# State-space scan block with attention, MLP and routed experts

A Trainium2 kernel in raw Bass, and a series of changes to it. Each change is traced through the code, then its result is given.

The kernel runs four phases on one NeuronCore, sharing the eight-bank PSUM tensor `bank`. `project_phase` projects and convolves the input and writes bf16 step parts and the B and C matrices to DRAM. `scan_phase` runs two teams of four samples through eight turns of 256 units, where tensor broadcasts, scalar makes decays, gpsimd and vector form `kept`, and vector updates `h`. `mix_phase` gates, normalizes and mixes each sample, and `expert_phase` scatters rows to `SLOTS`, runs 23 expert jobs and gathers the results. Counting semaphores, many started with a credit, order the engines inside a phase, and the first two phases end with a semaphore clear and an all-engine barrier.

## The inputs

The reference program's inputs, by name, type and shape:

~~~text
L0_attn_x: float32 [8, 512, 256]
L0_attn_in_proj_w: float32 [1024, 256]
L0_attn_conv_w: float32 [512, 1, 4]
L0_attn_conv_b: float32 [512]
L0_attn_x_proj_w: float32 [257, 512]
L0_attn_dt_proj_w: float32 [512, 1]
L0_attn_dt_proj_b: float32 [512]
L0_attn_A_log: float32 [1, 128]
L0_attn_norm_w: float32 [512]
L0_attn_out_proj_w: float32 [256, 512]
L0_ffn_w1_w: float32 [1024, 256]
L0_ffn_w1_s: float32 [1024]
L0_ffn_w2_w: float32 [1024, 256]
L0_ffn_w2_s: float32 [1024]
L0_ffn_h1_w: float32 [1024, 1024]
L0_ffn_h1_s: float32 [1024]
L0_ffn_h2_w: float32 [1024, 1024]
L0_ffn_h2_s: float32 [1024]
L0_ffn_w3_w: float32 [256, 1024]
L0_ffn_w3_s: float32 [256]
L1_attn_w_qkv: float32 [768, 256]
L1_attn_w_swiglu: float32 [512, 256]
L1_attn_w_out: float32 [256, 256]
L1_ffn_gate_w: float32 [256, 8]
L1_ffn_fc_w: float32 [8, 256, 1024]
L1_ffn_proj_w: float32 [8, 1024, 256]
~~~

## The kernel

This version passes the check below. Parts that the changes do not touch are left out, as marked.

~~~python
from contextlib import ExitStack
import concourse.bass as bass
from concourse import mybir
import numpy as np
F32 = mybir.dt.float32
BF16 = mybir.dt.bfloat16
U32 = mybir.dt.uint32
ALU = mybir.AluOpType
ACT = mybir.ActivationFunctionType
AX = mybir.AxisListType.X
P = 128
BATCH, SEQ, DIM = 8, 512, 256
INNER = 512
STATE = 128
TAPS = 4
HID = 1024
EXPERTS = 8
TT = SEQ // P
KD = DIM // P
KI = INNER // P
KH = HID // P
PARTS = 3
BLK = 32
BANK = 512
NORMS = 3
TILES = BATCH * TT
JOBS = 2 * BATCH + EXPERTS
RUN = JOBS - 1
LN_EPS = 1e-5
RMS_EPS = 1.1920929e-07
FIRST = 1
def hold(eng, passed):
    eng.sem_inc(passed, 1)
def project_phase(nc, bank, d, used):
    with ExitStack() as ctx:
        def sb(name, shape, dt=F32):
            return ctx.enter_context(nc.sbuf_tensor(name, shape, dt))
        counts = []
        def dma_sem(name):
            used.append(nc.alloc_semaphore(name))
            return used[-1]
        def sem(name):
            counts.append(dma_sem(name))
            return counts[-1]
# ... lines 45 to 55 left out
        bc = sb("p_bc", [P, 2, SEQ])
        r = sb("p_r", [P, TT])
        pre = sb("p_pre", [P, TT, INNER])
        mag = sb("p_mag", [P, TT, INNER])
        one = sb("p_one", [P, TT, INNER])
        lnw = sb("p_lnw", [P, TT, INNER])
        val = sb("p_val", [P, 2, TT, INNER])
        rest = sb("p_rest", [P, 2, TT, INNER])
        part = sb("p_part", [P, 2, PARTS, TT, INNER], BF16)
        wx_in = dma_sem("p_wx_in")
        w_in = dma_sem("p_w_in")
        x_in = dma_sem("p_x_in")
        pad0 = sem("p_pad0")
        xi_ps = sem("p_xi_ps")
        xi_cp = sem("p_xi_cp")
        tap = sem("p_tap")
        xc_ok = sem("p_xc_ok")
        bc_ps = sem("p_bc_ps")
        bc_cp = sem("p_bc_cp")
# ... lines 75 to 92 left out
        part_out = dma_sem("p_part_out")
        U0 = 4
        block = ctx.enter_context(nc.Block())
        @block.sync
        def _(sp):
            for q in counts:
                sp.sem_inc(q, FIRST)
            for dst, src in ((wx, "wxT"), (cw, "conv_w"), (cb, "conv_b"), (wbc, "wbcT"),
                             (dtw, "dt_w"), (dtb, "dt_b"), (ident, "ident")):
                sp.dma_start(dst[:], d[src]).then_inc(wx_in if src == "wxT" else w_in, 16)
            with sp.Fori(0, BATCH) as s:
                for c in range(2):
                    sp.wait_ge(bc_cp, FIRST + s * 2 + c + 1)
                    sp.dma_start(d["BC"][s * 2 + c], bc[:, c]).then_inc(bc_out, 16)
                sp.wait_ge(bc_out, 16 * 2 * (s + 1))
                sp.sem_inc(bc_free, 1)
                for v in range(2):
                    for c, ok in enumerate((hi_ok, mid_ok, lo_ok)):
                        sp.wait_ge(ok, FIRST + s * 2 + v + 1)
                        hold(sp, pad0)
                        sp.dma_start(d["STEP_SEQ"][v, c, s], part[:, v, c]).then_inc(part_out, 16)
                sp.wait_ge(part_out, 16 * 2 * PARTS * (s + 1))
                sp.sem_inc(part_free, 1)
        @block.gpsimd
        def _(pool):
            pool.dma_start(xT[:], d["xT"][0]).then_inc(x_in, 16)
            def cut(s):
                for v in range(2):
                    pool.wait_ge(mid_ok, FIRST + (s - 1) * 2 + v + 1)
                    pool.wait_ge(hi_ok, FIRST + s * 2 + v + 1)
                    pool.tensor_tensor(rest[:, v], val[:, v], part[:, v, 0], ALU.subtract).then_inc(rest_ok, 1)
                for v in range(2):
                    pool.wait_ge(mid_ok, FIRST + s * 2 + v + 1)
                    pool.wait_ge(rest_ok, FIRST + s * 2 + v + 1)
                    pool.tensor_tensor(part[:, v, 2], rest[:, v], part[:, v, 1], ALU.subtract).then_inc(lo_ok, 1)
            def load(s):
                pool.wait_ge(xi_ps, FIRST + s * KI)
                pool.dma_start(xT[:], d["xT"][s]).then_inc(x_in, 16)
            load(1)
            with pool.Fori(1, BATCH - 1) as s:
                load(s + 1)
                cut(s - 1)
            cut(BATCH - 2)
            cut(BATCH - 1)
        @block.tensor
        def _(pe):
            pe.wait_ge(wx_in, 16)
            def inner(s):
                pe.wait_ge(x_in, 16 * (s + 1))
                pe.wait_ge(xi_cp, FIRST + s * KI)
                for e in range(KI):
                    for k in range(KD):
                        mm = pe.matmul(bank[:, e], wx[:, k, e * P:(e + 1) * P], xT[:, k],
                                       start=(k == 0), stop=(k == KD - 1))
                    mm.then_inc(xi_ps, 1)
            def products(s):
                pe.wait_ge(val_ok, FIRST + s * 2)
                pe.wait_ge(xc_ok, FIRST + (s + 1) * KI)
                for i in range(TT):
                    for k in range(KI):
                        mm = pe.matmul(bank[:, U0 + 2, i:i + 1], xc[:, k, i * P:(i + 1) * P], wbc[:, k, 0:1],
                                       start=(k == 0), stop=(k == KI - 1))
                mm.then_inc(r_ps, 1)
                for c in range(2):
                    for k in range(KI):
                        mm = pe.matmul(bank[:, U0 + c], wbc[:, k, 1 + c * STATE:1 + (c + 1) * STATE],
                                       xc[:, k], start=(k == 0), stop=(k == KI - 1))
                    mm.then_inc(bc_ps, 1)
                for i in (3, 2, 0, 1):
                    if i < 2:
                        pe.wait_ge(bc_cp, FIRST + s * 2 + i + 1)
                    if i == 2:
                        pe.wait_ge(r_cp, FIRST + s + 1)
                    for k in range(KI):
                        mm = pe.transpose(bank[:, U0 + i, k * P:(k + 1) * P], xc[:, k, i * P:(i + 1) * P],
                                          ident[:])
                mm.then_inc(u_ps, 1)
            inner(0)
            pe.wait_ge(w_in, 16 * 6)
            with pe.Fori(0, BATCH - 1) as s:
                inner(s + 1)
                products(s)
            products(BATCH - 1)
        @block.scalar
        def _(act):
            def inner(s):
                act.wait_ge(pad0, FIRST + 1)
                act.wait_ge(tap, FIRST + s * KI * TAPS)
                for e in range(KI):
                    act.wait_ge(xi_ps, FIRST + s * KI + e + 1)
                    act.activation(xpad[:, e, TAPS - 1:], bank[:, e], ACT.Copy).then_inc(xi_cp, 1)
# ... lines 184 to 217 left out
                first_parts(s - 1)
                b_and_c(s)
                second_parts(s - 1)
            softplus(BATCH - 1)
            first_parts(BATCH - 1)
            second_parts(BATCH - 1)
        @block.vector
        def _(dve):
            dve.memset(xpad[:, :, 0:TAPS - 1], 0.0).then_inc(pad0, 1)
            dve.wait_ge(w_in, 16 * 6)
            dve.wait_ge(pad0, FIRST + 1)
            def taps(s, e):
                if e == 0:
                    dve.wait_ge(xc_ok, FIRST + s * KI)
                dve.wait_ge(xi_cp, FIRST + s * KI + e + 1)
                for t in range(TAPS):
                    if t == 0:
                        dve.tensor_scalar(conv[:, e], xpad[:, e, 0:SEQ], cw[:, e, 0:1], cb[:, e:e + 1],
                                          ALU.mult, ALU.add).then_inc(tap, 1)
                    else:
                        dve.wait_ge(tap, FIRST + (s * KI + e) * TAPS + t)
                        dve.scalar_tensor_tensor(out=conv[:, e], in0=xpad[:, e, t:t + SEQ],
                                                 scalar=cw[:, e, t:t + 1], in1=conv[:, e],
                                                 op0=ALU.mult, op1=ALU.add).then_inc(tap, 1)
# ... lines 242 to 285 left out
LANES = 4
TEAMS = BATCH // LANES
GROUP = 4
CHUNKS = BLK // GROUP
UNITS = LANES * BLK
READS = LANES * CHUNKS
HALVES = 2
TURNS = SEQ // (HALVES * BLK)
POOL_COLS = 352
DT_BANKS, V_BANKS, Y_BANKS = 2, 4, LANES // 2
A_SLOTS = 8
H_SLOTS = 2 * LANES * GROUP
CREDIT = HALVES * UNITS
AHEAD = 2
STORES = Y_BANKS * GROUP
COPY_AT = (12, 19)
STORE_AT = tuple(range(24, 24 + 12 * STORES, 12))
def scan_phase(nc, bank, d, used):
    with ExitStack() as ctx:
        def sb(name, shape, dt=F32):
            return ctx.enter_context(nc.sbuf_tensor(name, shape, dt))
        def sem(name):
            used.append(nc.alloc_semaphore(name))
            return used[-1]
# ... lines 310 to 312 left out
        step = sb("s_step", [P, HALVES, LANES, 2, INNER], BF16)
        bcol = sb("s_bcol", [P, HALVES, LANES, BLK])
        ccol = sb("s_ccol", [P, HALVES, LANES, BLK])
        cdiag = sb("s_cdiag", [P, HALVES, LANES, GROUP, CHUNKS, 32])
        decay = sb("s_decay", [P, A_SLOTS, INNER])
        kept = sb("s_kept", [P, LANES, INNER])
        h = sb("s_h", [P, H_SLOTS, INNER])
        y = sb("s_y", [P, Y_BANKS, INNER])
        w_in = sem("s_w_in")
        rest_zeroed = sem("s_rest_zeroed")
        h_zeroed = sem("s_h_zeroed")
        a_ok = sem("s_a_ok")
        in_blk = [sem(f"s_in_blk{k}") for k in range(HALVES)]
        diag_ok = sem("s_diag_ok")
        dt_ps = sem("s_dt_ps")
        v_ps = sem("s_v_ps")
        decay_ok = sem("s_decay_ok")
        pool_kept = sem("s_pool_kept")
        dve_kept = sem("s_dve_kept")
        h_ok = sem("s_h_ok")
# ... lines 333 to 341 left out
        IN_ONE = LANES * (2 * PARTS + 2) * 16
        def turns(team, it):
            return team * TURNS + it
        @block.sync
        def _(sp):
            sp.dma_start(pick[:], d["pick"]).then_inc(w_in, 16)
            sp.dma_start(a_log[:], d["A_log"]).then_inc(w_in, 16)
            with sp.Fori(0, TEAMS) as team:
                with sp.Fori(0, TURNS) as it:
                    n = turns(team, it)
                    for k in range(HALVES):
                        sp.wait_ge(h_ok, n * (HALVES * UNITS) + CREDIT + (k + 1 - HALVES) * UNITS)
                        hold(sp, sp_passed)
                        sp.wait_ge(diag_ok, n * (HALVES * LANES) + CREDIT + (k + 1 - HALVES) * LANES)
                        hold(sp, sp_passed)
                        for b in range(LANES):
                            s = team * LANES + b
                            for v in range(2):
                                for c in range(PARTS):
                                    sp.dma_start(step[c * BLK:(c + 1) * BLK, k, b, v],
                                                 d["STEP_BLK"][v, c, s * (SEQ // BLK) + it * HALVES + k]
                                                 ).then_inc(in_blk[k], 16)
                            for c, dst in ((0, bcol), (1, ccol)):
                                sp.dma_start(dst[:, k, b],
                                             d["BC"][s * 2 + c, :, bass.ds((it * HALVES + k) * BLK, BLK)]
                                             ).then_inc(in_blk[k], 16)
        @block.tensor
        def _(pe):
            pe.sem_inc(read_ok, CREDIT - LANES)
            pe.wait_ge(w_in, 32)
            pe.wait_ge(rest_zeroed, 2)
            pe.wait_ge(h_zeroed, 1)
            for j in range(Y_BANKS):
                for q in range(GROUP):
                    pe.matmul(bank[q * 32:(q + 1) * 32, Y0 + j], cdiag[:, 0, 0, q, 0], h[:, H_SLOTS - 1],
                              start=True, stop=False)
            def read_out(n, g, b):
                k, c = g // CHUNKS % HALVES, g % CHUNKS
                pe.wait_ge(h_ok, n * (HALVES * UNITS) + CREDIT + (g + 1) * GROUP * LANES - LANES + b + 1)
                if c == 0:
                    pe.wait_ge(diag_ok, (n * HALVES + k) * LANES + CREDIT + b + 1)
                if c == 0 and b % 2 == 0:
                    pe.wait_ge(y_cp, (n * HALVES + k) * Y_BANKS + CREDIT + b // 2 + 1)
                for q in range(GROUP):
                    slot = ((g * GROUP + q) * LANES + b) % H_SLOTS
                    mm = pe.matmul(bank[q * 32:(q + 1) * 32, Y0 + b // 2], cdiag[:, k, b, q, c],
                                   h[:, slot], start=(c == 0 and b % 2 == 0),
                                   stop=(c == CHUNKS - 1 and b % 2 == 1))
                mm.then_inc(read_ok, 1)
            with pe.Fori(0, TEAMS) as team:
                with pe.Fori(0, TURNS) as it:
                    n = turns(team, it)
                    u0 = n * (HALVES * UNITS)
                    def broadcast_dt(u):
                        k, t, b = u // UNITS, u % UNITS // LANES, u % LANES
                        if u % UNITS == 0:
                            pe.wait_ge(in_blk[k], (n + 1) * IN_ONE)
                        pe.wait_ge(decay_ok, u0 + CREDIT + u + 1 - DT_BANKS)
                        pe.matmul(bank[:, DT0 + u % DT_BANKS], pick[:, t], step[:, k, b, 0],
                                  start=True, stop=True).then_inc(dt_ps, 1)
                    for u in range(AHEAD):
                        broadcast_dt(u)
                    for u in range(HALVES * UNITS):
                        k, t, b = u // UNITS, u % UNITS // LANES, u % LANES
                        if u + AHEAD < HALVES * UNITS:
                            broadcast_dt(u + AHEAD)
                        pe.wait_ge(h_ok, u0 + CREDIT + u + 1 - V_BANKS)
                        pe.matmul(bank[:, V0 + u % V_BANKS], pick[:, t], step[:, k, b, 1],
                                  start=True, stop=True).then_inc(v_ps, 1)
                        if b == LANES - 1:
                            g = k * CHUNKS + t // GROUP
                            if g:
                                read_out(n, g - 1, t % GROUP)
                            elif t == 0:
                                for q in range(LANES):
                                    read_out(n, -1, q)
            for b in range(LANES):
                read_out(TEAMS * TURNS, -1, b)
        @block.scalar
        def _(act):
            act.sem_inc(decay_ok, CREDIT)
            act.sem_inc(y_cp, CREDIT)
            act.dma_start(a_neg[:, 0:1], d["A_log"]).then_inc(y_out, 16)
            act.wait_ge(y_out, 16)
            act.wait_ge(w_in, 32)
            act.activation(a_neg[:, 0:1], a_log[:], ACT.Exp).then_inc(a_ok, 1)
            act.wait_ge(a_ok, 1)
            act.activation(a_neg[:, 1:2], a_neg[:, 0:1], ACT.Copy, scale=-1.0).then_inc(a_ok, 1)
            act.wait_ge(a_ok, 2)
            def y_copy(m, j):
                act.wait_ge(read_ok, m * READS + CREDIT - (LANES - 2 * j - 2))
                act.wait_ge(y_out, m * (STORES * 16) + 16)
                act.activation(y[:, j], bank[:, Y0 + j], ACT.Copy).then_inc(y_cp, 1)
            def y_store(m, i):
                j, q = i // GROUP, i % GROUP
                act.wait_ge(y_cp, m * Y_BANKS + CREDIT + j + 1)
                act.dma_start(d["Y_BLK"][m, j, q], y[q * 32:q * 32 + 2 * CHUNKS, j]).then_inc(y_out, 16)
            with act.Fori(0, TEAMS) as team:
                with act.Fori(0, TURNS) as it:
                    n = turns(team, it)
                    u0 = n * (HALVES * UNITS)
                    for u in range(HALVES * UNITS):
                        act.wait_ge(dt_ps, u0 + u + 1)
                        act.wait_ge(pool_kept, u0 + CREDIT + u + 1 - A_SLOTS)
                        act.wait_ge(dve_kept, u0 + CREDIT + u + 1 - A_SLOTS)
                        act.activation(decay[:, u % A_SLOTS], bank[:, DT0 + u % DT_BANKS], ACT.Exp,
                                       scale=a_neg[:, 1:2]).then_inc(decay_ok, 1)
                        k, late = u // UNITS, u % UNITS
                        if late in COPY_AT:
                            y_copy(n * HALVES + k, COPY_AT.index(late))
                        if late in STORE_AT:
                            y_store(n * HALVES + k, STORE_AT.index(late))
            last = TEAMS * TURNS * HALVES
            for j in range(Y_BANKS):
                y_copy(last, j)
            for i in range(STORES):
                y_store(last, i)
            act.wait_ge(y_out, 16 + (last + 1) * STORES * 16)
        def kept_waits(eng, team, u0, u):
            eng.wait_ge(decay_ok, u0 + CREDIT + u + 1)
            eng.wait_ge(h_ok, u0 + CREDIT + u + 1 - LANES)
            if u < LANES:
                eng.wait_ge(h_zero, (team + 1) * LANES)
        @block.gpsimd
        def _(pool):
            pool.memset(step[PARTS * BLK:], 0.0).then_inc(rest_zeroed, 1)
            pool.wait_ge(rest_zeroed, 1)
            pool.memset(cdiag[:], 0.0).then_inc(rest_zeroed, 1)
            for i in range(JOBS * SEQ // (BATCH * SEQ)):
                pool.dma_start(d["SLOTS_FILL"][i], d["x_rows"]).then_inc(filled, 16)
            pool.sem_inc(pool_kept, CREDIT)
            pool.sem_inc(diag_ok, CREDIT)
            with pool.Fori(0, TEAMS) as team:
                with pool.Fori(0, TURNS) as it:
                    n = turns(team, it)
                    u0 = n * (HALVES * UNITS)
                    def diagonals(k):
                        pool.wait_ge(in_blk[k], (n + 1) * IN_ONE)
                        pool.wait_ge(rest_zeroed, 2)
                        pool.wait_ge(read_ok, (n * HALVES + k + 1 - HALVES) * READS + CREDIT)
                        for b in range(LANES):
                            flat = cdiag[:, k, b].rearrange("p q c m -> p q (c m)")
                            first = b % 2 * CHUNKS
                            hold(pool, passed)
                            pool.tensor_copy(flat[:, :, first:first + 33 * (CHUNKS - 1) + 1:33],
                                             ccol[:, k, b].rearrange("p (c q) -> p q c", q=GROUP)
                                             ).then_inc(diag_ok, 1)
                    for u in range(HALVES * UNITS):
                        if u % UNITS == LANES:
                            diagonals(u // UNITS)
                        kept_waits(pool, team, u0, u)
                        pool.tensor_tensor(kept[:, u % LANES, 0:POOL_COLS], decay[:, u % A_SLOTS, 0:POOL_COLS],
                                           h[:, (u - LANES) % H_SLOTS, 0:POOL_COLS], ALU.mult).then_inc(pool_kept, 1)
            pool.wait_ge(filled, 16 * (JOBS * SEQ // (BATCH * SEQ)))
        @block.vector
        def _(dve):
            dve.memset(h[:, H_SLOTS - LANES * GROUP:], 0.0).then_inc(h_zeroed, 1)
            dve.sem_inc(dve_kept, CREDIT)
            dve.sem_inc(h_ok, CREDIT)
            with dve.Fori(0, TEAMS) as team:
                dve.wait_ge(read_ok, team * (TURNS * HALVES * READS) + CREDIT)
                for b in range(LANES):
                    dve.memset(h[:, H_SLOTS - LANES + b], 0.0).then_inc(h_zero, 1)
                with dve.Fori(0, TURNS) as it:
                    n = turns(team, it)
                    u0 = n * (HALVES * UNITS)
                    def keep(u):
                        kept_waits(dve, team, u0, u)
                        dve.tensor_tensor(kept[:, u % LANES, POOL_COLS:], decay[:, u % A_SLOTS, POOL_COLS:],
                                          h[:, (u - LANES) % H_SLOTS, POOL_COLS:], ALU.mult).then_inc(dve_kept, 1)
                    keep(0)
                    for u in range(HALVES * UNITS):
                        k, t, b = u // UNITS, u % UNITS // LANES, u % LANES
                        if u + 1 < HALVES * UNITS:
                            keep(u + 1)
                        dve.wait_ge(pool_kept, u0 + CREDIT + u + 1)
                        dve.wait_ge(dve_kept, u0 + CREDIT + u + 1)
                        dve.wait_ge(v_ps, u0 + u + 1)
                        if u % (GROUP * LANES) == b:
                            dve.wait_ge(read_ok, n * (HALVES * READS) + CREDIT
                                        + (u // (GROUP * LANES) - 2) * LANES + b + 1)
                        if u % UNITS == 0:
                            dve.wait_ge(in_blk[k], (n + 1) * IN_ONE)
                        dve.scalar_tensor_tensor(out=h[:, u % H_SLOTS], in0=bank[:, V0 + u % V_BANKS],
                                                 scalar=bcol[:, k, b, t:t + 1], in1=kept[:, b],
                                                 op0=ALU.mult, op1=ALU.add).then_inc(h_ok, 1)
def mix_phase(nc, bank, d):
    with ExitStack() as ctx:
        def sb(name, shape, dt=F32):
            return ctx.enter_context(nc.sbuf_tensor(name, shape, dt))
        def sem(name):
            return ctx.enter_context(nc.semaphore(name))
# ... lines 534 to 560 left out
        DMA_SEMS = "y_in x_in xT_in out_dma".split()
        COUNTS = """const_ok z_ps z_ok sq rs_ln rs_ok g1 g_ok gT_ps gT_ok o_ps xt_ps xt_a xt_v res_ok
# ... lines 563 to 565 left out
        PER_NORM = "pre st_ok mv_ok ln_l ln_ok lnx".split()
        sems = {n: sem("m_" + n) for n in DMA_SEMS + COUNTS + [n + str(m) for n in PER_NORM for m in range(NORMS)]}
        def S(name, m=""):
            return sems[name + str(m)]
        WEIGHTS = {"gate": ("wz", "norm_w", "ident", "wo"), "mlp_in": ("w1", "w2", "s1", "s2"),
                   "mlp_1": ("h1", "sh1"), "mlp_2": ("h2", "sh2", "w3", "s3"), "attn": ("qkv", "swi", "wout")}
        w_in = {stage: sem("m_w_" + stage) for stage in WEIGHTS}
        def weights_in(eng, stage):
            eng.wait_ge(w_in[stage], 16 * len(WEIGHTS[stage]))
        def gated(s):
            return BATCH if isinstance(s, int) and s == BATCH - 1 else s + 2
        @block.sync
        def _(sp):
            for name, q in sems.items():
                if name not in DMA_SEMS:
                    sp.sem_inc(q, FIRST)
            def load(s):
                sp.wait_ge(S("o_ps"), FIRST + s * TT)
                if s >= 2:
                    sp.wait_ge(S("at_ps"), FIRST + (s - 1) * TT)
                for k in range(P // BLK):
                    sp.dma_start(yt[k * BLK:(k + 1) * BLK], d["Y_SEQ"][s // LANES, s % LANES, k]
                                 ).then_inc(S("y_in"), 16)
                sp.wait_ge(S("lnx", 0), FIRST + s * TT)
                sp.dma_start(xa[:], d["x_tiles"][s]).then_inc(S("x_in"), 16)
            def store(s):
                sp.wait_ge(S("lnx", 2), FIRST + (s + 1) * TT)
                sp.dma_start(d["MIXED"][s], xn2[:]).then_inc(S("out_dma"), 16)
                sp.wait_ge(S("out_dma"), 16 * (s + 1))
                sp.sem_inc(S("out_ok"), 1)
            for k in WEIGHTS["gate"]:
                sp.dma_start(w[k][:], d[k]).then_inc(w_in["gate"], 16)
            load(0)
            load(1)
            for s in range(BATCH):
                if s + 2 < BATCH:
                    load(s + 2)
                store(s)
        @block.gpsimd
        def _(pool):
            pool.memset(eps_ln, LN_EPS).then_inc(S("const_ok"), 1)
            pool.memset(eps_rms, RMS_EPS).then_inc(S("const_ok"), 1)
            pool.dma_start(xT[:], d["xT"][0]).then_inc(S("xT_in"), 16)
            for stage in list(WEIGHTS)[1:]:
                for k in WEIGHTS[stage]:
                    pool.dma_start(w[k][:], d[k]).then_inc(w_in[stage], 16)
            def keep(s):
                pool.wait_ge(S("lnx", 0), FIRST + (s + 1) * TT)
                pool.wait_ge(S("pre", 1), FIRST + s * TT)
                hold(pool, S("passed"))
                pool.tensor_copy(res[:], xn1[:]).then_inc(S("res_ok"), 1)
            with pool.Fori(0, BATCH - 1) as s:
                pool.wait_ge(S("z_ps"), FIRST + (s + 1) * TT)
                pool.dma_start(xT[:], d["xT"][s + 1]).then_inc(S("xT_in"), 16)
                keep(s)
            keep(BATCH - 1)
        @block.tensor
        def _(pe):
            def product(dst, lhs, rhs, n):
                for k in range(n):
                    mm = pe.matmul(dst, lhs(k), rhs(k), start=(k == 0), stop=(k == n - 1))
                return mm
            def half(first, i):
                return bank[:, first + i // 2, i % 2 * DIM:(i % 2 + 1) * DIM]
            def turn(src, ready, s, first):
                for i in range(TT):
                    pe.wait_ge(ready, FIRST + s * TT + i + 1)
# ... lines 633 to 774 left out
        def _(act):
            act.wait_ge(S("const_ok"), FIRST + 2)
            def inverse_root(dst, src, scale, eps, ln_sem, ok_sem, n):
                act.activation(dst, src, ACT.Ln, bias=eps, scale=scale).then_inc(ln_sem, 1)
                act.wait_ge(ln_sem, FIRST + n + 1)
                act.activation(dst, dst, ACT.Exp, scale=-0.5).then_inc(ok_sem, 1)
            def norm(s, m):
                act.wait_ge(S("mv_ok", m), FIRST + (s + 1) * TT)
                inverse_root(rstd[:, m], mv[:, m, :, 1], 1.0, eps_ln, S("ln_l", m), S("ln_ok", m), s)
            def mean_square(s):
                act.wait_ge(S("y_in"), 16 * (P // BLK) * (s + 1))
                for i in range(TT):
                    act.activation(gT[:, i], yt[:, i], ACT.Square, accum_out=sm[:, i:i + 1]).then_inc(S("sq"), 1)
# ... lines 788 to 820 left out
            def mean_square_x(s):
                act.wait_ge(S("o_ps"), FIRST + gated(s) * TT)
                for i in range(TT):
                    act.wait_ge(S("lnx", 1), FIRST + s * TT + i + 1)
                    act.activation(u[:, i, 0:DIM], x2[:, i], ACT.Square, accum_out=sm[:, 8 + i:9 + i]
                                   ).then_inc(S("xsq"), 1)
# ... lines 827 to 898 left out
        def _(dve):
            def statistics(s, m, src):
                for i in range(TT):
                    dve.wait_ge(S("pre", m), FIRST + s * TT + i + 1)
                    dve.bn_stats(st[:, m, i], src[:, i]).then_inc(S("st_ok", m), 1)
                for i in range(TT):
                    dve.wait_ge(S("st_ok", m), FIRST + s * TT + i + 1)
                    hold(dve, S("passed"))
                    dve.bn_aggr(mv[:, m, i], st[:, m, i]).then_inc(S("mv_ok", m), 1)
            def normed(s, m, src, dst):
                dve.wait_ge(S("mv_ok", m), FIRST + (s + 1) * TT)
                dve.wait_ge(S("ln_ok", m), FIRST + s + 1)
                for i in range(TT):
                    dve.tensor_scalar(dst[:, i], src[:, i], mv[:, m, i, 0:1], rstd[:, m, i:i + 1],
                                      ALU.subtract, ALU.mult).then_inc(S("lnx", m), 1)
            def gate(s):
                weights_in(dve, "gate")
                dve.wait_ge(S("rs_ok"), FIRST + s + 1)
                for i in range(TT):
                    dve.wait_ge(S("z_ok"), FIRST + s * TT + i + 1)
                    dve.scalar_tensor_tensor(out=yt[:, i], in0=yt[:, i], scalar=sm[:, 4 + i:5 + i], in1=sz[:, i],
                                             op0=ALU.mult, op1=ALU.mult).then_inc(S("g1"), 1)
                for i in range(TT):
                    dve.wait_ge(S("g1"), FIRST + s * TT + i + 1)
                    dve.tensor_tensor(yt[:, i], yt[:, i], w["norm_w"][:], ALU.mult).then_inc(S("g_ok"), 1)
            def add_gated(s):
                dve.wait_ge(S("x_in"), 16 * (s + 1))
                for i in range(TT):
                    dve.wait_ge(S("o_ps"), FIRST + s * TT + (i | 1) + 1)
                    dve.tensor_tensor(xa[:, i], xa[:, i], bank[:, S0 + i // 2, i % 2 * DIM:(i % 2 + 1) * DIM],
                                      ALU.add).then_inc(S("pre", 0), 1)
                statistics(s, 0, xa)
                dve.wait_ge(S("res_ok"), FIRST + s)
                normed(s, 0, xa, xn1)
            def normed_out(s):
                dve.wait_ge(S("xt_ps"), FIRST + s + 1)
                dve.tensor_copy(cT1[:, 1], bank[:, S0 + 3]).then_inc(S("xt_v"), 1)
            def hidden(s, j):
                if j == 0:
                    weights_in(dve, "mlp_in")
                dve.wait_ge(S("silu_ok"), FIRST + s * KH + j + 1)
                dve.wait_ge(S("up_ps"), FIRST + s * KH + j + 1)
                dve.scalar_tensor_tensor(out=ma[:, j], in0=bank[:, 2 + j % 2], scalar=w["s2"][:, j:j + 1],
                                         in1=mb[:, j], op0=ALU.mult, op1=ALU.mult).then_inc(S("hid_ok"), 1)
            def add_mlp(s):
                weights_in(dve, "mlp_2")
                dve.wait_ge(S("lnx", 2), FIRST + s * TT)
                for i in range(TT):
                    dve.wait_ge(S("w3_ps"), FIRST + s * TT + (i | 1) + 1)
                    dve.tensor_tensor(x2[:, i], bank[:, i // 2, i % 2 * DIM:(i % 2 + 1) * DIM], w["s3"][:],
                                      ALU.mult).then_inc(S("w3_s"), 1)
                dve.wait_ge(S("res_ok"), FIRST + s + 1)
                for i in range(TT):
                    dve.wait_ge(S("w3_s"), FIRST + s * TT + i + 1)
                    dve.tensor_tensor(x2[:, i], x2[:, i], res[:, i], ALU.add).then_inc(S("pre", 1), 1)
                statistics(s, 1, x2)
            def to_unit(s):
                dve.wait_ge(S("xrs_ok"), FIRST + s + 1)
                dve.wait_ge(S("lnx", 1), FIRST + (s + 1) * TT)
                dve.wait_ge(S("out_ok"), FIRST + s)
                for i in range(TT):
# ... lines 960 to 972 left out
            def attend(s):
                kv, one = (lambda c: u[:, 4 + c]), (lambda c: u[:, 6 + c])
                cw, ckv = (lambda c: qk[:, c]), (lambda c: qk[:, 2 + c])
                for c in range(KD):
                    n = s * KD + c + 1
                    dve.wait_ge(S("ew_ok"), FIRST + n)
                    dve.wait_ge(S("v_ps"), FIRST + n)
                    dve.tensor_tensor(kv(c), u[:, c], bank[:, S0 + 2 + c], ALU.mult).then_inc(S("kv_ok"), 1)
                    dve.memset(one(c), 1.0).then_inc(S("one_ok"), 1)
# ... lines 982 to 1049 left out
LEAD = 4
def expert_phase(nc, bank, d, out):
    with ExitStack() as ctx:
        def sb(name, shape, dt=F32):
            return ctx.enter_context(nc.sbuf_tensor(name, shape, dt))
        def sem(name):
            return ctx.enter_context(nc.semaphore(name))
# ... lines 1057 to 1106 left out
        NW = len(names)
# ... lines 1108 to 1110 left out
        def _(sp):
            for k in names:
                sp.dma_start(w[k][:], d[k]).then_inc(w_in, 16)
            for s in range(BATCH):
                sp.dma_start(x[:, s * TT:(s + 1) * TT], d["MIXED"][s]).then_inc(x_in[s], 16)
            sp.sem_inc(made_free, LEAD)
            sp.dma_start(made[:, 0, 0, 0:1], d["pcol"]).then_inc(made_out, 16)
            sp.wait_ge(scattered, 16 * 2 * TILES)
            for j in range(2):
                sp.dma_start(xs[:, j], d["SLOT_TILES"][j]).then_inc(xs_in[j], 16)
            def store(j, slot_):
                sp.wait_ge(made_ok, LEAD + 2 * (j + 1))
                hold(sp, sp_passed)
                sp.wait_ge(made_out, 16 * (j + 1))
                sp.sem_inc(made_free, 1)
                sp.dma_start(d["EXPERT_OUT_TILES"][j], made[:, slot_]).then_inc(made_out, 16)
            with sp.Fori(0, (RUN - 1) // 2) as it:
                for r in range(2):
                    j = it * 2 + r
                    sp.wait_ge(T_ps, LEAD + j + 1)
                    hold(sp, sp_passed)
                    sp.dma_start(xs[:, r], d["SLOT_TILES"][j + 2]).then_inc(xs_in[r], 16)
                    store(j, r)
            store(RUN - 1, (RUN - 1) % 2)
            sp.wait_ge(made_out, 16 * (RUN + 1))
            sp.sem_inc(all_out, 1)
            for s in range(BATCH):
                sp.wait_ge(y_ok, (s + 1) * TT)
                sp.dma_start(out[s], got[:, 0, s * TT:(s + 1) * TT]).then_inc(out_dma, 16)
            sp.wait_ge(out_dma, 16 * BATCH)
        @block.gpsimd
        def _(pool):
            pool.memset(eps[:], LN_EPS).then_inc(eps_ok, 1)
            def fetch(j):
                if j >= 2:
                    pool.wait_ge(up_ps, LEAD + (j - 1) * KH)
                pool.indirect_dma_start(fc[:, j % 2], None, d["FC_ROWS"],
                                        bass.IndirectOffsetOnAxis(ap=rows[:, j:j + 1], axis=0)).then_inc(fc_in[j % 2], 16)
                if j >= 2:
                    pool.wait_ge(down_ps, LEAD + (j - 1) * 2)
                pool.indirect_dma_start(pj[:, j % 2], None, d["PJ_ROWS"],
                                        bass.IndirectOffsetOnAxis(ap=rows[:, j:j + 1], axis=0)).then_inc(pj_in[j % 2], 16)
            pool.wait_ge(rows_ok, 1)
            for j in range(2):
                fetch(j)
            for s in range(BATCH):
                pool.wait_ge(x_in[s], 16)
            pool.wait_ge(slot_ok, 1)
            for c in range(TILES):
                for k in range(2):
                    pool.indirect_dma_start(d["SLOTS"], bass.IndirectOffsetOnAxis(ap=slot[:, k, c:c + 1], axis=0),
                                            x[:, c], None).then_inc(scattered, 16)
            for j in range(2, RUN):
                fetch(j)
            pool.wait_ge(all_out, 1)
            for c in range(TILES):
                for k in range(2):
                    pool.indirect_dma_start(got[:, k, c], None, d["EXPERT_OUT"],
                                            bass.IndirectOffsetOnAxis(ap=slot[:, k, c:c + 1], axis=0)
                                            ).then_inc(got_in[c // TT], 16)
# ... lines 1171 to 1245 left out
        def _(act):
            for q in (T_a, up_ok):
                act.sem_inc(q, LEAD)
            for s in range(BATCH):
                act.wait_ge(turn_ps, s + 1)
                if s >= 2:
                    act.wait_ge(lg_ps, s - 1)
                act.activation(cT[:, s % 2, 0], bank[:, s % 2 * KD], ACT.Copy).then_inc(turn_a, 1)
            act.wait_ge(shifted, 1)
            act.activation(ex[:], ex[:], ACT.Exp).then_inc(ex_ok, 1)
            act.wait_ge(lg_ps, BATCH)
            def turned(j):
                act.wait_ge(T_ps, LEAD + j + 1)
                act.activation(cT[:, 0, 0], bank[:, T0], ACT.Copy).then_inc(T_a, 1)
            def gelu(j, r):
                act.wait_ge(down_ps, LEAD + 2 * (j - 1))
                for m in range(KH):
                    act.wait_ge(up_ps, LEAD + j * KH + m + 1)
                    act.activation(hid[:, r, m], bank[:, m % 4], ACT.Gelu).then_inc(up_ok, 1)
            turned(0)
            gelu(0, 0)
            turned(1)
            with act.Fori(0, (RUN - 1) // 2) as it:
                for r in range(2):
                    gelu(it * 2 + 1 + r, (r + 1) % 2)
                    turned(it * 2 + 2 + r)
            act.wait_ge(eps_ok, 1)
            for s in range(BATCH):
                tiles = slice(s * TT, (s + 1) * TT)
                act.wait_ge(mv_ok, (s + 1) * TT)
                act.activation(rstd[:, tiles], mv[:, tiles, 1], ACT.Ln, bias=eps[:, 0:1]).then_inc(ln_l, 1)
                act.wait_ge(ln_l, s + 1)
                act.activation(rstd[:, tiles], rstd[:, tiles], ACT.Exp, scale=-0.5).then_inc(ln_ok, 1)
        @block.vector
        def _(dve):
# ... lines 1281 to 1303 left out
            dve.wait_ge(atf_ok, 1)
            dve.wait_ge(w_in, 16 * NW)
            lane = w["lane"][:].rearrange("p (c e) -> p c e", e=EXPERTS)
            for k in range(2):
                dve.tensor_tensor(pick[:, k], lane, atf[:, :, k:k + 1].broadcast_to(per_expert), ALU.is_equal
                                  ).then_inc(pick_ok, 1)
            dve.wait_ge(pick_ok, 2)
            dve.tensor_tensor(both[:], pick[:, 0], pick[:, 1], ALU.add).then_inc(both_ok, 1)
            dve.wait_ge(cnt_ps, 2)
            tiles, running, earlier = count[:, 0], count[:, 1], count[:, 2]
# ... lines 1314 to 1348 left out
            for k in range(2):
                dve.tensor_tensor(placed[:, k], pick[:, k], place[:], ALU.mult).then_inc(placed_ok, 1)
            dve.wait_ge(placed_ok, 2)
            dve.tensor_reduce(slotf[:], placed[:], AX, ALU.add).then_inc(slotf_ok, 1)
# ... lines 1353 to 1400 left out
def block_kernel(nc, d, out):
    with ExitStack() as ctx:
        bank = ctx.enter_context(nc.psum_tensor("bank", [P, 8, BANK], F32))
        step = nc.dram_tensor("step_parts", (2 * PARTS * BATCH * SEQ, INNER), BF16, kind="Internal").ap()
        bcm = nc.dram_tensor("b_and_c", (BATCH * 2 * STATE, SEQ), F32, kind="Internal").ap()
        y = nc.dram_tensor("y_scan", (LANES * BLK + BATCH * SEQ, INNER), F32, kind="Internal").ap()
# ... lines 1407 to 1409 left out
        d["BC"] = bcm.rearrange("(n p) t -> n p t", p=P)
        d["Y_BLK"] = y.rearrange("(m j r q) d -> m j q r d", j=Y_BANKS, r=2 * CHUNKS, q=GROUP)
        d["Y_SEQ"] = y[LANES * BLK:].rearrange("(g i k b r) d -> g b k r i d", g=TEAMS, k=P // BLK,
                                               b=LANES, r=BLK)
        mixed = nc.dram_tensor("mixed", (BATCH, P, TT, DIM), F32, kind="Internal").ap()
        slots = nc.dram_tensor("slots", (JOBS * SEQ, DIM), F32, kind="Internal").ap()
        outs = nc.dram_tensor("expert_out", (RUN * SEQ, DIM), F32, kind="Internal").ap()
        d["MIXED"] = mixed
        d["SLOTS"], d["EXPERT_OUT"] = slots, outs
        d["SLOTS_FILL"] = slots.rearrange("(n r) d -> n r d", r=BATCH * SEQ)
        d["x_rows"] = d["x_tiles"].rearrange("s p i d -> (s p i) d")
        d["SLOT_TILES"] = slots.rearrange("(j i p) d -> j p i d", i=TT, p=P)
        d["EXPERT_OUT_TILES"] = outs.rearrange("(j i p) d -> j p i d", i=TT, p=P)
        d["FC_ROWS"] = d["fc"].rearrange("e p k h -> (e p) (k h)")
        d["PJ_ROWS"] = d["pj"].rearrange("e p k h -> (e p) (k h)")
        for phase in (project_phase, scan_phase):
            used = []
            phase(nc, bank, d, used)
            nc.clear_and_free_semaphores(used)
            nc.all_engine_barrier()
        mix_phase(nc, bank, d)
        expert_phase(nc, bank, d, out)
def kernel(**inputs):
# ... lines 1433 to 1435 left out
    def tall(a):
        return a.reshape(a.shape[0] // P, P, -1).transpose(1, 0, 2)
    def row(a):
        return np.broadcast_to(a.reshape(1, -1), (P, a.size))
# ... lines 1440 to 1448 left out
    arrays = {
# ... lines 1450 to 1464 left out
        "lane": row(np.tile(np.arange(EXPERTS, dtype=np.float32), TILES)),
        "before": np.triu(np.ones((P, P), np.float32), 1), "ones": np.ones((P, P), np.float32),
        "fresh": row(np.tile((np.arange(TILES) > 0).astype(np.float32), EXPERTS)),
# ... lines 1468 to 1472 left out
    for k, a in arrays.items():
        a = np.ascontiguousarray(a)
        feed[f"in_{k}"] = a
        d[k] = nc.dram_tensor(f"in_{k}", a.shape, mybir.dt.from_np(a.dtype), kind="ExternalInput").ap()
    out = nc.dram_tensor("out", (BATCH, P, TT, DIM), F32, kind="ExternalOutput").ap()
# ... lines 1478 to 1481 left out
~~~

## The check

Each version is built for the chip and then run in the instruction-level simulator with its race detector on. The run must end, and the outputs must be finite and agree with the reference within bounds. A version can fail by a data race (a PSUM bank conflict among them), a semaphore race, a deadlock, NaN or inf, wrong values, a read of memory that it has not written, or a refusal by the build. The simulator fills memory that was never written with NaN and refuses most reads of bytes that still belong to an earlier tile.

## Change 1, to the kernel above

~~~diff
--- before.py
+++ after.py
@@ -62,7 +62,6 @@
         val = sb("p_val", [P, 2, TT, INNER])
         rest = sb("p_rest", [P, 2, TT, INNER])
         part = sb("p_part", [P, 2, PARTS, TT, INNER], BF16)
-        wx_in = dma_sem("p_wx_in")
         w_in = dma_sem("p_w_in")
         x_in = dma_sem("p_x_in")
         pad0 = sem("p_pad0")
@@ -99,7 +98,7 @@
                 sp.sem_inc(q, FIRST)
             for dst, src in ((wx, "wxT"), (cw, "conv_w"), (cb, "conv_b"), (wbc, "wbcT"),
                              (dtw, "dt_w"), (dtb, "dt_b"), (ident, "ident")):
-                sp.dma_start(dst[:], d[src]).then_inc(wx_in if src == "wxT" else w_in, 16)
+                sp.dma_start(dst[:], d[src]).then_inc(w_in, 16)
             with sp.Fori(0, BATCH) as s:
                 for c in range(2):
                     sp.wait_ge(bc_cp, FIRST + s * 2 + c + 1)
@@ -136,7 +135,7 @@
             cut(BATCH - 1)
         @block.tensor
         def _(pe):
-            pe.wait_ge(wx_in, 16)
+            pe.wait_ge(w_in, 16 * 7)
             def inner(s):
                 pe.wait_ge(x_in, 16 * (s + 1))
                 pe.wait_ge(xi_cp, FIRST + s * KI)
@@ -296,7 +295,6 @@
 A_SLOTS = 8
 H_SLOTS = 2 * LANES * GROUP
 CREDIT = HALVES * UNITS
-AHEAD = 2
 STORES = Y_BANKS * GROUP
 COPY_AT = (12, 19)
 STORE_AT = tuple(range(24, 24 + 12 * STORES, 12))
@@ -319,8 +317,7 @@
         h = sb("s_h", [P, H_SLOTS, INNER])
         y = sb("s_y", [P, Y_BANKS, INNER])
         w_in = sem("s_w_in")
-        rest_zeroed = sem("s_rest_zeroed")
-        h_zeroed = sem("s_h_zeroed")
+        zeroed = sem("s_zeroed")
         a_ok = sem("s_a_ok")
         in_blk = [sem(f"s_in_blk{k}") for k in range(HALVES)]
         diag_ok = sem("s_diag_ok")
@@ -369,11 +366,10 @@
         def _(pe):
             pe.sem_inc(read_ok, CREDIT - LANES)
             pe.wait_ge(w_in, 32)
-            pe.wait_ge(rest_zeroed, 2)
-            pe.wait_ge(h_zeroed, 1)
+            pe.wait_ge(zeroed, 3)
             for j in range(Y_BANKS):
                 for q in range(GROUP):
-                    pe.matmul(bank[q * 32:(q + 1) * 32, Y0 + j], cdiag[:, 0, 0, q, 0], h[:, H_SLOTS - 1],
+                    pe.matmul(bank[q * 32:(q + 1) * 32, Y0 + j], cdiag[:, 0, 0, q, 0], h[:, 0],
                               start=True, stop=False)
             def read_out(n, g, b):
                 k, c = g // CHUNKS % HALVES, g % CHUNKS
@@ -392,29 +388,23 @@
                 with pe.Fori(0, TURNS) as it:
                     n = turns(team, it)
                     u0 = n * (HALVES * UNITS)
-                    def broadcast_dt(u):
-                        k, t, b = u // UNITS, u % UNITS // LANES, u % LANES
-                        if u % UNITS == 0:
-                            pe.wait_ge(in_blk[k], (n + 1) * IN_ONE)
-                        pe.wait_ge(decay_ok, u0 + CREDIT + u + 1 - DT_BANKS)
-                        pe.matmul(bank[:, DT0 + u % DT_BANKS], pick[:, t], step[:, k, b, 0],
-                                  start=True, stop=True).then_inc(dt_ps, 1)
-                    for u in range(AHEAD):
-                        broadcast_dt(u)
-                    for u in range(HALVES * UNITS):
-                        k, t, b = u // UNITS, u % UNITS // LANES, u % LANES
-                        if u + AHEAD < HALVES * UNITS:
-                            broadcast_dt(u + AHEAD)
-                        pe.wait_ge(h_ok, u0 + CREDIT + u + 1 - V_BANKS)
-                        pe.matmul(bank[:, V0 + u % V_BANKS], pick[:, t], step[:, k, b, 1],
-                                  start=True, stop=True).then_inc(v_ps, 1)
-                        if b == LANES - 1:
+                    for k in range(HALVES):
+                        pe.wait_ge(in_blk[k], (n + 1) * IN_ONE)
+                        for t in range(BLK):
+                            for b in range(LANES):
+                                u = k * UNITS + LANES * t + b
+                                pe.wait_ge(decay_ok, u0 + CREDIT + u + 1 - DT_BANKS)
+                                pe.matmul(bank[:, DT0 + u % DT_BANKS], pick[:, t], step[:, k, b, 0],
+                                          start=True, stop=True).then_inc(dt_ps, 1)
+                                pe.wait_ge(h_ok, u0 + CREDIT + u + 1 - V_BANKS)
+                                pe.matmul(bank[:, V0 + u % V_BANKS], pick[:, t], step[:, k, b, 1],
+                                          start=True, stop=True).then_inc(v_ps, 1)
                             g = k * CHUNKS + t // GROUP
                             if g:
                                 read_out(n, g - 1, t % GROUP)
                             elif t == 0:
-                                for q in range(LANES):
-                                    read_out(n, -1, q)
+                                for b in range(LANES):
+                                    read_out(n, -1, b)
             for b in range(LANES):
                 read_out(TEAMS * TURNS, -1, b)
         @block.scalar
@@ -464,9 +454,7 @@
                 eng.wait_ge(h_zero, (team + 1) * LANES)
         @block.gpsimd
         def _(pool):
-            pool.memset(step[PARTS * BLK:], 0.0).then_inc(rest_zeroed, 1)
-            pool.wait_ge(rest_zeroed, 1)
-            pool.memset(cdiag[:], 0.0).then_inc(rest_zeroed, 1)
+            pool.memset(step[PARTS * BLK:], 0.0).then_inc(zeroed, 1)
             for i in range(JOBS * SEQ // (BATCH * SEQ)):
                 pool.dma_start(d["SLOTS_FILL"][i], d["x_rows"]).then_inc(filled, 16)
             pool.sem_inc(pool_kept, CREDIT)
@@ -477,7 +465,7 @@
                     u0 = n * (HALVES * UNITS)
                     def diagonals(k):
                         pool.wait_ge(in_blk[k], (n + 1) * IN_ONE)
-                        pool.wait_ge(rest_zeroed, 2)
+                        pool.wait_ge(zeroed, 3)
                         pool.wait_ge(read_ok, (n * HALVES + k + 1 - HALVES) * READS + CREDIT)
                         for b in range(LANES):
                             flat = cdiag[:, k, b].rearrange("p q c m -> p q (c m)")
@@ -495,7 +483,8 @@
             pool.wait_ge(filled, 16 * (JOBS * SEQ // (BATCH * SEQ)))
         @block.vector
         def _(dve):
-            dve.memset(h[:, H_SLOTS - LANES * GROUP:], 0.0).then_inc(h_zeroed, 1)
+            dve.memset(cdiag[:], 0.0).then_inc(zeroed, 1)
+            dve.memset(h[:], 0.0).then_inc(zeroed, 1)
             dve.sem_inc(dve_kept, CREDIT)
             dve.sem_inc(h_ok, CREDIT)
             with dve.Fori(0, TEAMS) as team:
~~~

The change counts all seven projection weight loads on `w_in`, merges the scan's zeroing semaphores into `zeroed` with `cdiag` and all of `h` cleared on the vector engine, and drops the `broadcast_dt` lookahead. Two things are to be checked: whether three increments of `zeroed` order every memset before its readers, and whether each engine's `w_in` threshold implies that the weights it reads have landed.

`zeroed` gets three increments: gpsimd's memset of `step[PARTS * BLK:]` and the vector engine's memsets of `cdiag` and `h`. Three is the whole total, so a wait for 3 needs all of them. The tensor engine waits for it before its first matmul on `cdiag` and `h[:, 0]`, and gpsimd waits in `diagonals` before writing `cdiag`. The vector engine's later memset of `h` waits for `read_ok` at 256; the tensor engine sets 252, and the last four come from `read_out` calls behind its own `zeroed` wait. This place holds.

On `w_in` seven loads add 16 each, 112 in all. The tensor engine asks for 112 first, so its later `16 * 6` is already met. The vector engine still has `dve.wait_ge(w_in, 16 * 6)` with nothing before it that implies 112. Any six of seven loads give 96, and DMAs need not complete in issue order, so two sets of increments can meet that wait: a semaphore race.

On a chip the printed reads of `cw` and `cb` in `taps` would still be covered, since `xi_cp` follows matmuls issued after 112.

Verdict: it fails with a semaphore race.

Result: the version failed with a semaphore race.

~~~text
SemaphoreRace: DVE (I-519) waits for semaphore $100 p_w_in >= 96, which can be met by SP (I-76) (incremented it to 16), SP (I-77) (incremented it to 32), SP (I-78) (incremented it to 48), SP (I-79) (incremented it to 64), SP (I-80) (incremented it to 80), SP (I-81) (incremented it to 96) and also by SP (I-77) (incremented it to 32), SP (I-78) (incremented it to 48), SP (I-79) (incremented it to 64), SP (I-80) (incremented it to 80), SP (I-81) (incremented it to 96), SP (I-82) (incremented it to 112): on hardware the wait may pass after either.
~~~

## Change 2, to the kernel above

~~~diff
--- before.py
+++ after.py
@@ -62,7 +62,6 @@
         val = sb("p_val", [P, 2, TT, INNER])
         rest = sb("p_rest", [P, 2, TT, INNER])
         part = sb("p_part", [P, 2, PARTS, TT, INNER], BF16)
-        wx_in = dma_sem("p_wx_in")
         w_in = dma_sem("p_w_in")
         x_in = dma_sem("p_x_in")
         pad0 = sem("p_pad0")
@@ -99,7 +98,7 @@
                 sp.sem_inc(q, FIRST)
             for dst, src in ((wx, "wxT"), (cw, "conv_w"), (cb, "conv_b"), (wbc, "wbcT"),
                              (dtw, "dt_w"), (dtb, "dt_b"), (ident, "ident")):
-                sp.dma_start(dst[:], d[src]).then_inc(wx_in if src == "wxT" else w_in, 16)
+                sp.dma_start(dst[:], d[src]).then_inc(w_in, 16)
             with sp.Fori(0, BATCH) as s:
                 for c in range(2):
                     sp.wait_ge(bc_cp, FIRST + s * 2 + c + 1)
@@ -136,7 +135,7 @@
             cut(BATCH - 1)
         @block.tensor
         def _(pe):
-            pe.wait_ge(wx_in, 16)
+            pe.wait_ge(w_in, 16 * 7)
             def inner(s):
                 pe.wait_ge(x_in, 16 * (s + 1))
                 pe.wait_ge(xi_cp, FIRST + s * KI)
@@ -168,7 +167,6 @@
                                           ident[:])
                 mm.then_inc(u_ps, 1)
             inner(0)
-            pe.wait_ge(w_in, 16 * 6)
             with pe.Fori(0, BATCH - 1) as s:
                 inner(s + 1)
                 products(s)
@@ -224,7 +222,7 @@
         @block.vector
         def _(dve):
             dve.memset(xpad[:, :, 0:TAPS - 1], 0.0).then_inc(pad0, 1)
-            dve.wait_ge(w_in, 16 * 6)
+            dve.wait_ge(w_in, 16 * 7)
             dve.wait_ge(pad0, FIRST + 1)
             def taps(s, e):
                 if e == 0:
@@ -319,8 +317,7 @@
         h = sb("s_h", [P, H_SLOTS, INNER])
         y = sb("s_y", [P, Y_BANKS, INNER])
         w_in = sem("s_w_in")
-        rest_zeroed = sem("s_rest_zeroed")
-        h_zeroed = sem("s_h_zeroed")
+        zeroed = sem("s_zeroed")
         a_ok = sem("s_a_ok")
         in_blk = [sem(f"s_in_blk{k}") for k in range(HALVES)]
         diag_ok = sem("s_diag_ok")
@@ -369,11 +366,10 @@
         def _(pe):
             pe.sem_inc(read_ok, CREDIT - LANES)
             pe.wait_ge(w_in, 32)
-            pe.wait_ge(rest_zeroed, 2)
-            pe.wait_ge(h_zeroed, 1)
+            pe.wait_ge(zeroed, 3)
             for j in range(Y_BANKS):
                 for q in range(GROUP):
-                    pe.matmul(bank[q * 32:(q + 1) * 32, Y0 + j], cdiag[:, 0, 0, q, 0], h[:, H_SLOTS - 1],
+                    pe.matmul(bank[q * 32:(q + 1) * 32, Y0 + j], cdiag[:, 0, 0, q, 0], h[:, 0],
                               start=True, stop=False)
             def read_out(n, g, b):
                 k, c = g // CHUNKS % HALVES, g % CHUNKS
@@ -464,9 +460,7 @@
                 eng.wait_ge(h_zero, (team + 1) * LANES)
         @block.gpsimd
         def _(pool):
-            pool.memset(step[PARTS * BLK:], 0.0).then_inc(rest_zeroed, 1)
-            pool.wait_ge(rest_zeroed, 1)
-            pool.memset(cdiag[:], 0.0).then_inc(rest_zeroed, 1)
+            pool.memset(step[PARTS * BLK:], 0.0).then_inc(zeroed, 1)
             for i in range(JOBS * SEQ // (BATCH * SEQ)):
                 pool.dma_start(d["SLOTS_FILL"][i], d["x_rows"]).then_inc(filled, 16)
             pool.sem_inc(pool_kept, CREDIT)
@@ -477,7 +471,7 @@
                     u0 = n * (HALVES * UNITS)
                     def diagonals(k):
                         pool.wait_ge(in_blk[k], (n + 1) * IN_ONE)
-                        pool.wait_ge(rest_zeroed, 2)
+                        pool.wait_ge(zeroed, 3)
                         pool.wait_ge(read_ok, (n * HALVES + k + 1 - HALVES) * READS + CREDIT)
                         for b in range(LANES):
                             flat = cdiag[:, k, b].rearrange("p q c m -> p q (c m)")
@@ -495,7 +489,8 @@
             pool.wait_ge(filled, 16 * (JOBS * SEQ // (BATCH * SEQ)))
         @block.vector
         def _(dve):
-            dve.memset(h[:, H_SLOTS - LANES * GROUP:], 0.0).then_inc(h_zeroed, 1)
+            dve.memset(cdiag[:], 0.0).then_inc(zeroed, 1)
+            dve.memset(h[:], 0.0).then_inc(zeroed, 1)
             dve.sem_inc(dve_kept, CREDIT)
             dve.sem_inc(h_ok, CREDIT)
             with dve.Fori(0, TEAMS) as team:
~~~

The change counts all seven projection weight loads on `w_in` with waits for `16 * 7`, and merges the scan's zeroing semaphores into `zeroed`, with `cdiag` and all of `h` cleared on the vector engine. Two things are to be checked: whether every reader of the weights is ordered after its load through `w_in`, and whether `zeroed` at three orders all the memsets before later accesses to `step`, `cdiag` and `h`.

Seven loads add 16 each to `w_in`, and the two printed waits ask for 16 * 7 = 112, the whole total. No smaller set of loads reaches it, whatever order they complete in. The tensor engine waits at the top of its block, ahead of `wx` in `inner` and of `wbc` and `ident` in `products`, so the removed second wait asked for nothing more. The vector engine waits before `taps` reads `cw` and `cb`. The scalar engine's copies in `inner` wait for `xi_ps`, which past `FIRST` only matmuls behind 112 raise. The sync engine issues all seven before any wait, so 112 is always reached.

`zeroed` gets one increment from gpsimd's memset of `step` and two from the vector engine's memsets of `cdiag` and `h`, none behind a wait, so 3 means all three. The tensor engine's first reads and gpsimd's writes in `diagonals` stand behind it. The vector engine rewrites slots of `h` only after `read_ok` reaches 256: the tensor engine grants 252, and four `read_out` calls behind `zeroed` add the rest. Gpsimd reads `h` only after `h_zero`. Both places hold.

Verdict: it passes the check.

Result: the version passed the check.

## Change 3, on top of change 2

~~~diff
--- before.py
+++ after.py
@@ -294,7 +294,6 @@
 A_SLOTS = 8
 H_SLOTS = 2 * LANES * GROUP
 CREDIT = HALVES * UNITS
-AHEAD = 2
 STORES = Y_BANKS * GROUP
 COPY_AT = (12, 19)
 STORE_AT = tuple(range(24, 24 + 12 * STORES, 12))
@@ -388,29 +387,23 @@
                 with pe.Fori(0, TURNS) as it:
                     n = turns(team, it)
                     u0 = n * (HALVES * UNITS)
-                    def broadcast_dt(u):
-                        k, t, b = u // UNITS, u % UNITS // LANES, u % LANES
-                        if u % UNITS == 0:
-                            pe.wait_ge(in_blk[k], (n + 1) * IN_ONE)
-                        pe.wait_ge(decay_ok, u0 + CREDIT + u + 1 - DT_BANKS)
-                        pe.matmul(bank[:, DT0 + u % DT_BANKS], pick[:, t], step[:, k, b, 0],
-                                  start=True, stop=True).then_inc(dt_ps, 1)
-                    for u in range(AHEAD):
-                        broadcast_dt(u)
-                    for u in range(HALVES * UNITS):
-                        k, t, b = u // UNITS, u % UNITS // LANES, u % LANES
-                        if u + AHEAD < HALVES * UNITS:
-                            broadcast_dt(u + AHEAD)
-                        pe.wait_ge(h_ok, u0 + CREDIT + u + 1 - V_BANKS)
-                        pe.matmul(bank[:, V0 + u % V_BANKS], pick[:, t], step[:, k, b, 1],
-                                  start=True, stop=True).then_inc(v_ps, 1)
-                        if b == LANES - 1:
+                    for k in range(HALVES):
+                        pe.wait_ge(in_blk[k], (n + 1) * IN_ONE)
+                        for t in range(BLK):
+                            for b in range(LANES):
+                                u = k * UNITS + LANES * t + b
+                                pe.wait_ge(decay_ok, u0 + CREDIT + u + 1 - DT_BANKS)
+                                pe.matmul(bank[:, DT0 + u % DT_BANKS], pick[:, t], step[:, k, b, 0],
+                                          start=True, stop=True).then_inc(dt_ps, 1)
+                                pe.wait_ge(h_ok, u0 + CREDIT + u + 1 - V_BANKS)
+                                pe.matmul(bank[:, V0 + u % V_BANKS], pick[:, t], step[:, k, b, 1],
+                                          start=True, stop=True).then_inc(v_ps, 1)
                             g = k * CHUNKS + t // GROUP
                             if g:
                                 read_out(n, g - 1, t % GROUP)
                             elif t == 0:
-                                for q in range(LANES):
-                                    read_out(n, -1, q)
+                                for b in range(LANES):
+                                    read_out(n, -1, b)
             for b in range(LANES):
                 read_out(TEAMS * TURNS, -1, b)
         @block.scalar
@@ -919,7 +912,7 @@
             def add_gated(s):
                 dve.wait_ge(S("x_in"), 16 * (s + 1))
                 for i in range(TT):
-                    dve.wait_ge(S("o_ps"), FIRST + s * TT + (i | 1) + 1)
+                    dve.wait_ge(S("o_ps"), FIRST + s * TT + i + 1)
                     dve.tensor_tensor(xa[:, i], xa[:, i], bank[:, S0 + i // 2, i % 2 * DIM:(i % 2 + 1) * DIM],
                                       ALU.add).then_inc(S("pre", 0), 1)
                 statistics(s, 0, xa)
~~~

The change issues each unit's dt and v matmuls together without the `broadcast_dt` lookahead, and makes `add_gated` wait on `o_ps` for tile `i` alone rather than for its pair. Two things are to be checked: whether the new matmul order lets the waits on `decay_ok` and `h_ok` always be met, and whether `add_gated` reads a bank of `bank` only when the tensor engine is not writing it.

In the new order dt `u` waits for decay u - 2 and v `u` for h u - 4. Decay `u` needs dt `u` and the kept products of u - 8. The vector engine issues `keep(u + 1)` before h `u`, which asks for dt u + 1, and that needs decay u - 1 and, being issued behind v `u`, h u - 4. `read_out(n, g - 1, b)` waits for unit 16g - 4 + b, while dt and v up to 16g + 3 are already issued. No wait points forward, so the scan advances.

`add_gated` reads `bank[:, S0 + i // 2, i % 2 * DIM:(i % 2 + 1) * DIM]`: with `DIM` 256, tiles 0 and 1 are the two halves of one 2 KiB bank. For `s` 0 and `i` 0 the wait is now `o_ps` at 2, one tile above `FIRST`. The tensor engine can be writing tile 1 into the other half. It cannot be held back for the read of tile 0, since the version it starts from made that read wait for tile 1.

Disjoint columns do not help. The skill's PSUM page says two engines on one bank and quadrant collide whichever bytes they touch. Nothing orders the vector read against the tensor write.

Verdict: it fails with a data race.

Result: the version failed with a data race.

~~~text
PsumBankConflict: PSUM bank conflict (core 0): DVE READ(bank) and the earlier PE WRITE(bank) both use PSUM bank 4, partitions 0-31, and nothing orders them: the earlier instruction is PE instruction #12728 and engine DVE is only synchronized with PE instructions through #12724. Two engines may not access one 2048-byte PSUM bank within the same 32-partition quadrant at the same time, reads included and whether or not their bytes overlap (here partitions 0-127 on PE and 0-127 on DVE): the bank is one single-ported RAM per partition and the hardware does not arbitrate. On trn2 the NEFF runs to completion and NRT reports TRAINIUM_NC_ERROR_TYPE_PSUM_COLLISION (NRT_EXEC_COMPLETED_WITH_ERR, code 1004), a colliding read can return corrupted data and a colliding Activation or DVE write is mostly dropped; measured for every pairing of a PE write, an Activation read or write and a DVE read or write in one block, clean across quadrants and across banks. Order the two with a semaphore wait, or put them on different banks. (neuron-cc's scheduler fences such pairs, in a pass concourse does not run; Tile serializes the accesses to each PSUM bank.)
[cut]
~~~

## Change 4, to the kernel above

This one passes the check and is taken as given; later changes start from it.

~~~diff
--- before.py
+++ after.py
@@ -492,7 +492,6 @@
                         kept_waits(pool, team, u0, u)
                         pool.tensor_tensor(kept[:, u % LANES, 0:POOL_COLS], decay[:, u % A_SLOTS, 0:POOL_COLS],
                                            h[:, (u - LANES) % H_SLOTS, 0:POOL_COLS], ALU.mult).then_inc(pool_kept, 1)
-            pool.wait_ge(filled, 16 * (JOBS * SEQ // (BATCH * SEQ)))
         @block.vector
         def _(dve):
             dve.memset(h[:, H_SLOTS - LANES * GROUP:], 0.0).then_inc(h_zeroed, 1)
~~~

## Change 5, on top of change 4

~~~diff
--- before.py
+++ after.py
@@ -1415,8 +1415,8 @@
         outs = nc.dram_tensor("expert_out", (RUN * SEQ, DIM), F32, kind="Internal").ap()
         d["MIXED"] = mixed
         d["SLOTS"], d["EXPERT_OUT"] = slots, outs
-        d["SLOTS_FILL"] = slots.rearrange("(n r) d -> n r d", r=BATCH * SEQ)
-        d["x_rows"] = d["x_tiles"].rearrange("s p i d -> (s p i) d")
+        d["SLOTS_FILL"] = slots.rearrange("(n r) d -> n r d", n=TEAMS * TURNS)
+        d["x_rows"] = d["x_tiles"].rearrange("s p i d -> (s p i) d")[0:JOBS * SEQ // (TEAMS * TURNS)]
         d["SLOT_TILES"] = slots.rearrange("(j i p) d -> j p i d", i=TT, p=P)
         d["EXPERT_OUT_TILES"] = outs.rearrange("(j i p) d -> j p i d", i=TT, p=P)
         d["FC_ROWS"] = d["fc"].rearrange("e p k h -> (e p) (k h)")
~~~

The change divides `SLOTS_FILL` into `TEAMS * TURNS` pieces and cuts `x_rows` to the length of one piece, leaving gpsimd's fill loop as it was. Two things are to be checked: whether each fill is ordered before the scatter into the same rows of `SLOTS`, and whether the loop's DMAs and the scatter together write every row that is read through `SLOT_TILES`.

Gpsimd issues the fills at the start of `scan_phase`. The scatter comes in `expert_phase`, behind `pool.wait_ge(x_in[s], 16)` for all eight loads of `MIXED`. The version it starts from has no wait on `filled`, and the change alters nothing in that order. It is not what decides: the count of rows below is the same whichever lands first.

`slots` has `JOBS * SEQ` = 24 * 512 = 12288 rows. A piece is now 12288 / 16 = 768 rows, and `x_rows` is cut to 768. The loop still runs `JOBS * SEQ // (BATCH * SEQ)` = 12288 // 4096 = 3 times, so it fills rows 0 to 2303. The scatter writes `TILES` * 2 = 64 tiles of 128 rows, 8192 rows at most. Together at most 10496 rows are written.

The sync engine reads `SLOT_TILES[0]` and `[1]`, then `[j + 2]` for `j` from 0 to 21: all 24 tiles, 12288 rows. At least 1792 of the rows read were never written, and such memory holds NaN. The loads from `slots` into `xs` carry NaN.

Verdict: it produces NaN or inf.

Result: the version produced NaN or inf.

~~~text
NonfiniteError: slots has 59392 nan elements, 45.3125%
~~~
